# Graph attention layer: norm, ReLU, QKV projections, adjacency-masked softmax, residual add

A Trainium2 kernel in Tile, and a series of changes to it. Each change is traced through the code, then its result is given.

The 128 graphs are handled in 32 groups of four, and each group passes through three slices: `qk0`, `v` and `qk1`. Group 0 uses plain matmuls (`plain_slice`); later groups use 15 products of prepared sums (`slice_z`), each with seven zones that accumulate in four PSUM `pairs` and are collected in SBUF `home` tiles. Side work such as loads, norms, transposes, scores and attention is placed by slot number in `todo`: a plain entry runs behind that slot's matmuls, and a "post" entry runs after its evacuation. Generators in `between` are advanced by `turn` between matmuls. Semaphores come from tracked reads and writes of tiles, so what a read returns is set by the order in which the code issues the accesses.

## The inputs

The reference program's inputs, by name, type and shape:

~~~text
x: float32 [128, 128, 768]
adj: float32 [128, 128, 128]
L0_gnn_Wq: float32 [768, 768]
L0_gnn_bq: float32 [768]
L0_gnn_Wk: float32 [768, 768]
L0_gnn_bk: float32 [768]
L0_gnn_Wv: float32 [768, 768]
L0_gnn_bv: float32 [768]
L0_gnn_beta: float32 []
~~~

## The kernel

This version passes the check below. Parts that the changes do not touch are left out, as marked.

~~~python
import math
from collections import deque
from contextlib import ExitStack
import concourse.bass as bass
import concourse.tile as tile
from concourse import mybir
from concourse.masks import make_identity
from concourse._compat import with_exitstack
F32 = mybir.dt.float32
I32 = mybir.dt.int32
U8 = mybir.dt.uint8
AF = mybir.ActivationFunctionType
ALU = mybir.AluOpType
AX = mybir.AxisListType
P = 128
HEADS = 12
GRP = 4
EPS = 1e-5
MASKED = -9000000000000000.0
SCORE_CAP = 60.0
BIAS_CAP = 20.0
SUM_CAP = 1e15
TINY = 1e-30
# ... lines 24 to 37 left out
):
    nc = tc.nc
    keep = ctx.enter_context(tc.tile_pool(name="keep", bufs=1))
    bad = keep.tile([1, 1], I32, name="bad")
# ... lines 42 to 46 left out
PRODUCTS = (
# ... lines 48 to 50 left out
    ("S10", "T10", "b", (((1, 0), 1),)),
    ("A10", "TX", "d", (((1, 1), -1), ((1, 2), 1))),
    ("S6", "T6", "a", (((0, 0), -1),)),
    ("A00", "B01", "c", (((0, 2), -1),)),
    ("S7", "T7", "b", (((0, 0), 1),)),
    ("A12", "T4", "d", (((1, 0), -1),)),
    ("S14", "B21", "c", (((0, 1), 1),)),
    ("S0", "T0", "a", (((0, 2), 1),)),
    ("A01", "T13", "b", (((0, 1), 1),)),
    ("A02", "T1", "c", (((0, 0), 1),)),
    ("S5", "B22", "a", (((1, 2), 1),)),
    ("S11", "T11", "b", (((1, 1), 1),)),
)
SUMS_A = (
    ("S1", "A10", "A11", -1), ("S9", "A01", "S1", 1), ("S2", "S9", "A00", -1), ("S6", "S2", "A02", 1),
    ("S10", "A11", "A12", 1), ("S7", "A01", "S10", -1), ("S0", "S1", "S6", -1), ("S5", "A12", "S6", -1),
    ("S14", "S7", "A02", 1), ("S11", "A11", "A01", -1),
)
SUMS_B = (
    ("TX", "B02", "B12", 1), ("T9", "-TX", "B01", -1), ("T12", "-TX", "B00", -1),
    ("T11", "B11", "T9", -1), ("T11", "T11", "B21", -1),
    ("T2", "B01", "B02", 1), ("T2", "T2", "B22", 1),
    ("T0", "B00", "B02", 1), ("T6", "T0", "B22", 1), ("T1", "T6", "B20", 1), ("T1", "T1", "B21", -1),
    ("T10", "T0", "B10", 1), ("T10", "T10", "B12", 1), ("T7", "T10", "B21", -1), ("T4", "T10", "B20", -1),
    ("T13", "B11", "T10", -1),
)
PREPARED = (
    (("TX", "T9", "T12", "T11"), ("T9", "T12", "T11", "TX")),
    (("T2",), ("T2", "B01", "B21", "B22")),
    (("T0", "T6", "T1", "T10"), ("T6", "T1", "T0")),
    (("T7", "T4", "T13"), ("T7", "T4", "T13", "T10")),
)
SC_AT = 1
WARM = 13
ZORDER = (1, 0, 3, 5, 2, 7, 10, 6, 11, 13, 4, 9, 14, 8, 12)
QORDER = (4, 0, 1, 8, 2, 3, 5, 6, 7, 10, 9, 11, 13, 12, 14)
LORDER = (1, 4, 0, 8, 5, 2, 10, 3, 6, 7, 13, 9, 11, 12, 14)
ORDER = {"qk0": ZORDER, "v": ZORDER, "qk1": QORDER}
RING = 5
RESIDENT = (3, 7, 10, 14, 18, 22, 25, 29, 33, 37, 40, 44)
SPOT = ("S7", "S0", "S5", "S14", "S11", "S6", "S1", "S9", "S10", "S2")
LAG = {("v", 8): 4, ("v", 12): 5}
ZONES = (5, 1, 2, 3, 4, 0, 6)
LEFT = (6, 2, 1, 4, 3, 5, 0)
RIGHT = (3, 4, 2, 0, 1, 5, 6)
@with_exitstack
def direct(ctx, tc, x, adj, wq, bq, wk, bk, wv, bv, beta, out, bad):
    nc = tc.nc
    B, N, D = x.shape
    HD = D // HEADS
    NC = D // P
    NG = B // GRP
    W = GRP * N
    H2 = W // 2
    VH = D // 2
    VE = HD + 1
    ISCALE = math.sqrt(HD)
    SQ = 32
    NB = P // SQ
    QD = D // NB
    assert N == P and 2 * HD == P and B % GRP == 0 and W == 512 and NC == 6 and GRP == 4
    const = ctx.enter_context(tc.tile_pool(name="const", bufs=1))
    work = ctx.enter_context(tc.tile_pool(name="work", bufs=4))
    stat = ctx.enter_context(tc.tile_pool(name="stat", bufs=4))
    dram = ctx.enter_context(tc.tile_pool(name="dram", bufs=1, space=bass.MemoryType.DRAM))
    psum = ctx.enter_context(tc.tile_pool(name="psum", bufs=1, space=bass.MemoryType.PSUM))
    pairs = deque(psum.tile([P, 2, W], F32, name=f"pair{i}") for i in range(4))
    take, give = pairs.popleft, pairs.append
    xg, xp, A, full, wide, biasT, vt, qk = {}, {}, {}, {}, {}, {}, {}, {}
    RAW = NC * 6 * P
    sbig = const.tile([P, 2 * RAW + 2 * D + 2 * P], F32, name="sbig")
    def flat(lo, hi):
        return sbig[:, lo:hi]
    def block(i):
        return flat(7 * P * i, 7 * P * (i + 1)).rearrange("p (z n) -> p z n", n=P)
    spare = 7 * P * (len(SPOT) + 1)
    half_homes = [flat(spare + i * D // 2, spare + (i + 1) * D // 2) for i in range(2)]
    def home_x(G, r):
        if (G, r) in ((0, 0), (1, 1)):
            t = flat(2 * RAW, 2 * RAW + 2 * D).rearrange("p (m f) -> p m f", f=QD)
        else:
            t = work.tile([P, 2 * NB, QD], F32, tag="x", name=f"x_{G}_{r}", bufs=1)
        xp[G, r] = t
        for g in range(2):
            xg[G, 2 * r + g] = t[:, g * NB:(g + 1) * NB, :]
        return t
    def load_x(G, r):
        home_x(G, r)
        src = x[G * GRP + 2 * r:G * GRP + 2 * r + 2].rearrange("g (b i) (a f) -> a i (g b) f", i=SQ, a=NB)
        for a in range(NB):
            nc.sync.dma_start(xp[G, r][a * SQ:(a + 1) * SQ], src[a])
    home_x(0, 0)
    for g in range(2):
        t = xg[0, g]
        for h, engine in enumerate((nc.sync, nc.scalar)):
            rows = slice(h * HD, (h + 1) * HD)
            engine.dma_start(t[rows].rearrange("p b f -> p (b f)"), x[g, rows])
    spot = 2 * RAW + 2 * D
    ident = flat(spot, spot + P)
    make_identity(nc, ident)
    mean8 = flat(spot + P, spot + 2 * P).rearrange("p (a i) -> p a i", i=SQ)
    nhalf = const.tile([P, 1], F32, name="nhalf")
    nc.gpsimd.memset(nhalf, -0.5)
    ones = const.tile([P, 1], F32, name="ones")
    nc.gpsimd.memset(ones, 1.0)
    masked = const.tile([P, 1], F32, name="masked")
    nc.gpsimd.memset(masked, MASKED)
    beta_s = const.tile([P, 1], F32, name="beta_s")
    NS = 2 * NG + 1
    seen = const.tile([P, NS], F32, name="seen")
    over = const.tile([P, NS + 24], F32, name="over")
    nc.gpsimd.memset(seen, 0.0)
    vring = [const.tile([P, 2 * GRP, VE], F32, name=f"v{i}") for i in range(6)]
    nv = [0]
    wt = {}
    rows_of = {}
    for name, w in (("q", wq), ("k", wk), ("v", wv)):
        rows_of[name] = w.rearrange("(a c j) n -> a j c n", a=NB, j=SQ)
    def load_cols(engine, t, name, at, chunks=slice(0, NC)):
        for a in range(NB):
            engine.dma_start(t[a * SQ:(a + 1) * SQ], rows_of[name][a][:, chunks, at:at + t.shape[-1]])
    def raw_qk(u, t, parts, engines=(nc.sync, nc.sync)):
        v = t.rearrange("p (c i j n) -> p c i j n", c=NC, i=2, j=3)
        for lo, hi in parts:
            for i, name in enumerate(("q", "k")):
                load_cols(engines[i], v[:, :, i, lo:hi].rearrange("p c j n -> p c (j n)"), name, (lo + 3 * u) * P)
        for k in range(3):
            for j in range(3):
                wt[f"qk{u}", f"B{k}{j}"] = v[:, 2 * k:2 * k + 2, :, j]
    def raw_v():
        t = flat(RAW, RAW + NC * 4 * P).rearrange("p (c n) -> p c n", c=NC)
        own = flat(RAW + NC * 4 * P, 2 * RAW).rearrange("p (c n) -> p c n", c=NC)
        load_cols(nc.sync, t, "v", 0)
        load_cols(nc.sync, own, "v", 4 * P)
        for k in range(3):
            for j in range(3):
                b = t[:, :, j * 2 * P:(j + 1) * 2 * P] if j < 2 else own
                wt["v", f"B{k}{j}"] = b[:, 2 * k:2 * k + 2].rearrange("p c (i n) -> p c i n", i=2)
    sequence = [(sl, n) for sl in ("qk0", "v", "qk1") for n in ORDER[sl]]
    resident = {key: const.tile([P, 7, P], F32, name=f"res_{key[0]}_{key[1]}") for key in (sequence[at] for at in RESIDENT)}
    kept, tz = {}, {}
    def quarters(t):
        return t[:, 0:6].rearrange("p (c z) n -> p c z n", c=2)[:, :, 0:2]
    def prepare(sl):
        def home(name):
            n = [i for i, p in enumerate(PRODUCTS) if p[1] == name][0]
            if (sl, n) in resident:
                return resident[sl, n]
            return work.tile([P, 7, P], F32, tag="T", name=f"prep_{sl}_{n}", bufs=RING)
        def rest(n, t, b11, b12, b22):
            nc.vector.tensor_tensor(t[:, 6], b12, b11, ALU.subtract)
            nc.vector.tensor_tensor(t[:, 2], b22, b12, ALU.add)
            nc.gpsimd.tensor_tensor(t[:, 4], t[:, 1], t[:, 6], ALU.add)
            nc.gpsimd.tensor_tensor(t[:, 5], t[:, 0], t[:, 4], ALU.subtract)
            if (sl, n) not in resident:
                k = kept[sl, n] = dram.tile([P, 7, P], F32, name=f"kept_{sl}_{n}")
                nc.sync.dma_start(k, t)
        made = {}
        def sums(name):
            for out, a, b, sign in SUMS_B:
                if out == name:
                    if out not in made:
                        made[out] = home(out)
                    at = [quarters(made[q]) if q in made else wt[sl, q] for q in (a.strip("-"), b)]
                    op = ALU.add if sign > 0 else ALU.subtract
                    if a[0] == "-":
                        nc.vector.scalar_tensor_tensor(quarters(made[out]), at[0], -1.0, at[1], op0=ALU.mult, op1=op)
                    else:
                        nc.vector.tensor_tensor(quarters(made[out]), at[0], at[1], op)
        def finish(name):
            n = [i for i, p in enumerate(PRODUCTS) if p[1] == name][0]
            if name in made:
                t = made[name]
                rest(n, t, t[:, 3], t[:, 4], t[:, 1])
            else:
                t, b = home(name), wt[sl, name]
                for z, c, i in ((3, 1, 0), (0, 0, 0), (1, 0, 1)):
                    nc.scalar.copy(t[:, z], b[:, c, i])
                rest(n, t, b[:, 1, 0], b[:, 1, 1], b[:, 0, 1])
# ... lines 230 to 236 left out
    def order_of(G, sl):
        return LORDER if G == NG - 1 and sl == "qk1" else ORDER[sl]
# ... lines 239 to 241 left out
    def load_T():
        if nt[0] < len(ring):
            G, sl, n = ring[nt[0]]
            nt[0] += 1
            t = tz[G, sl, n] = work.tile([P, 7, P], F32, tag="T", name=f"T_{G}_{sl}_{n}", bufs=RING)
            nc.sync.dma_start(t, kept[sl, n])
# ... lines 248 to 251 left out
    tables = const.tile([P, 1], F32, name="tables")
    loaded = nc.scalar.activation(tables, nhalf, AF.Relu)
    beta_c = const.tile([P, 1], F32, name="beta_c")
    nc.scalar.dma_start(beta_c, beta[None, :].to_broadcast([P, 1]))
    bqk = const.tile([P, 3, NC], F32, name="bqk")
    bqk_rows = work.tile([2 * NC, P], F32, tag="xo", name="bqk_rows", bufs=3)
    nc.scalar.dma_start(bqk_rows[0:NC], bq.rearrange("(c p) -> c p", p=P))
    nc.scalar.dma_start(bqk_rows[NC:2 * NC], bk.rearrange("(c p) -> c p", p=P))
    bv_b = const.tile([P, D], F32, name="bv_b")
    st, pm, rstd, shift = {}, {}, {}, {}
    def stats(G, g):
        if G not in st:
            st[G] = work.tile([P, GRP * NB, nc.vector.BN_STATS_DIM], F32, tag="xo", name=f"st_{G}", bufs=3)
        for b in range(NB):
            nc.vector.bn_stats(st[G][:, g * NB + b, :], xg[G, g][:, b, :])
    def halves(G, lo, hi, n):
        return st[G].rearrange("p b (h m) -> p b h m", h=2)[:, lo:hi, :, n]
    def moments_1(G, lo, hi):
# ... lines 270 to 275 left out
        mean = stat.tile([P, n], F32, tag="mean", name=f"mean_{G}_{lo}", bufs=1)
        nc.vector.tensor_reduce(mean, pm[G, lo][:, 0], AX.X, ALU.add)
        d = stat.tile([P, n, 2], F32, tag="dev", name=f"dev_{G}_{lo}", bufs=1)
# ... lines 279 to 282 left out
    def moments_2(G, lo, hi, mean, d):
        n = hi - lo
        for q in range(0, P, HD):
            nc.tensor.matmul(pm[G, lo][q:q + HD, 1], mean8.rearrange("p a i -> p (a i)")[:, q:q + HD], d,
                             start=True, stop=True)
        ve = stat.tile([P, n], F32, tag="ve", name=f"ve_{G}_{lo}", bufs=1)
        nc.vector.tensor_reduce(ve, pm[G, lo][:, 1], AX.X, ALU.add)
        give(pm[G, lo, "bank"])
        nc.vector.tensor_scalar(ve, ve, -1.0, EPS, op0=ALU.mult, op1=ALU.add)
        r = stat.tile([P, n], F32, tag="rstd", name=f"rstd_{G}_{lo}", bufs=1)
        nc.gpsimd.tensor_tensor(r, ve, nhalf.to_broadcast([P, n]), ALU.pow)
        t = stat.tile([P, n], F32, tag="shift", name=f"shift_{G}_{lo}", bufs=1)
        shifted = nc.gpsimd.tensor_tensor(t, mean, r, ALU.mult)
# ... lines 296 to 298 left out
    rows = {}
    def load_half(G, n):
        g, h = n // 2, n % 2
        if G == 2 or n % 3 == 2:
            t = work.tile([P, VH], F32, tag="adj", name=f"half_{G}_{g}_{h}", bufs=1)
        else:
            t = half_homes[n % 3]
        rows[G, g, h] = t
        nc.sync.dma_start(t, x[G * GRP + g, :, h * VH:(h + 1) * VH])
    def half_stats(G, n):
        g, h = n // 2, n % 2
        if n == 0:
            rows[G] = stat.tile([P, GRP, 2, nc.vector.BN_STATS_DIM], F32, tag="strow", name=f"strow_{G}", bufs=1)
            rows[G, "mv"] = stat.tile([P, GRP, nc.vector.BN_AGGR_DIM], F32, tag="mvrow", name=f"mvrow_{G}", bufs=1)
        nc.vector.bn_stats(rows[G][:, g, h, :], rows.pop((G, g, h)))
        if h:
            nc.vector.bn_aggr(rows[G, "mv"][:, g, :], rows[G][:, g])
    def row_moments(G):
        mv = rows[G, "mv"]
        ve = stat.tile([P, GRP], F32, tag="verow", name=f"verow_{G}", bufs=1)
        nc.vector.tensor_scalar(ve, mv[:, :, 1], EPS, None, op0=ALU.add)
        mean = stat.tile([P, GRP], F32, tag="meanrow", name=f"meanrow_{G}", bufs=1)
        nc.vector.tensor_scalar(mean, mv[:, :, 0], -1.0, None, op0=ALU.mult)
        t = stat.tile([P, 2, GRP], F32, tag="row2", name=f"row2_{G}", bufs=1)
        nc.gpsimd.tensor_tensor(t[:, 0], ve, nhalf.to_broadcast([P, GRP]), ALU.pow)
        nc.gpsimd.tensor_tensor(t[:, 1], mean, t[:, 0], ALU.mult)
        to = stat.tile([P, NB, 2, GRP], F32, tag="block2", name=f"block2_{G}", bufs=1)
        turned = dram.tile([SQ, NB, 2 * GRP], F32, name=f"turned_{G}")
        later(lambda: nc.sync.dma_start(turned.rearrange("i b s -> b i s"), t.rearrange("p s g -> p (s g)")), 5)
        later(lambda: nc.sync.dma_start(to.rearrange("p b s g -> p (b s g)"),
                                        turned.rearrange("i b s -> i (b s)")[None].to_broadcast([NB, SQ, NB * 2 * GRP])), 8)
        for g in range(GRP):
            for b in range(NB):
                rstd[G, g * NB + b], shift[G, g * NB + b] = to[:, b, 0, g:g + 1], to[:, b, 1, g:g + 1]
    def norm(G, g, lo=0, hi=NB):
        for b in range(lo, hi):
            t = xg[G, g][:, b, :]
            n = g * NB + b
            nc.scalar.activation(t, t, AF.Relu, bias=shift[G, n], scale=rstd[G, n])
    def home_A(G, name):
        t = wide[G, name] = work.tile([P, 2 * GRP, P], F32, tag=name, name=f"{name}_{G}", bufs=1 + (name[1] == "0"))
        full[G, name] = t[:, 0:7]
        A[G, name] = t[:, GRP:2 * GRP].rearrange("p (c g) n -> p c (g n)", c=2)
        return A[G, name]
    def to_hT(G, r, k):
        t = home_A(G, f"A{r}{k}")
        src = xp[G, r].rearrange("p m (c j) -> p c m j", c=NC)[:, 2 * k:2 * k + 2]
        return nc.vector.transpose(t.rearrange("p c (m i) -> p c m i", i=SQ), src)
    def sum_acts(G, name):
        _, a, b, sign = [row for row in SUMS_A if row[0] == name][0]
        t = full[G, name] = block(SPOT.index(name))
        nc.vector.tensor_tensor(t, full[G, a], full[G, b], ALU.add if sign > 0 else ALU.subtract)
    def inner(G, name):
        t = wide[G, name]
        e = nc.gpsimd
        e.tensor_tensor(t[:, 0:2], t[:, 7:8].to_broadcast([P, 2, P]), t[:, 5:7], ALU.subtract)
        e.tensor_tensor(t[:, 2], t[:, 6], t[:, 0], ALU.subtract)
        e.tensor_tensor(t[:, 3], t[:, 4], t[:, 2], ALU.subtract)
    def load_adj(G):
        t = work.tile([P, GRP, NB, SQ], F32, tag="adj", name=f"adj_{G}", bufs=1)
        src = adj[G * GRP:(G + 1) * GRP].rearrange("g (b i) (a j) -> a i (g b) j", i=SQ, a=NB)
        for a in range(NB):
            nc.sync.dma_start(t[a * SQ:(a + 1) * SQ].rearrange("p g b j -> p (g b) j"), src[a])
        return t
    turned = {}
    def bias_steps(G):
        raw = turned.pop((G, "raw")).rearrange("p g b j -> p g (b j)")
        t = biasT[G] = work.tile([P, GRP, N], F32, tag="biasT", name=f"biasT_{G}", bufs=2)
        nc.vector.transpose(t, raw)
        nc.scalar.activation(raw, raw, AF.Square, scale=beta_s)
        yield
        nc.vector.tensor_reduce(seen[:, NG + G:NG + G + 1], raw.rearrange("p g n -> p (g n)"), AX.X, ALU.max)
        yield
        nc.vector.tensor_scalar(raw, t, 0.0, 0.0, op0=ALU.is_gt, op1=ALU.is_equal)
        nc.vector.tensor_scalar(t, t, beta_c, BIAS_CAP * ISCALE, op0=ALU.mult, op1=ALU.min)
        yield
        nc.vector.copy_predicated(t, raw.bitcast(I32), masked[:, :, None].to_broadcast([P, GRP, N]))
    banks = {}
    between, deferred, weighing, trailing = deque(), deque(), deque(), deque()
    def later(f, slots=1):
        while len(deferred) < slots:
            deferred.append([])
        deferred[slots - 1].append(f)
    def overdue():
        if deferred:
            for f in deferred.popleft():
                f()
    def turn():
        while between and next(between[0], None) is None:
            between.popleft()
    homes = deque(const.tile([P, 7, P], F32, name=f"home{i}") for i in range(6))
    home_of = {}
    def home_qk(G, sl, r, j, zones=False):
        t = home_of[G, sl, r, j] = homes.popleft()
        return t if zones else t[:, 0:4].rearrange("p (i g) n -> p i (g n)", i=2)
    def leave(*key):
        homes.append(home_of.pop(key))
    def side(G, u, r, j, i, g):
        t = qk[G, f"qk{u}", r, j]
        if t.shape[1] == 2:
            return t[:, i, g * N:(g + 1) * N]
        return t[:, (3, 4, 0, 6)[2 * g + i], :]
    left = {}
    def product_z(G, sl, n):
# ... lines 403 to 411 left out
        for at, z in enumerate(ZONES):
# ... lines 413 to 415 left out
            for q in range(0, P, HD):
                nc.tensor.matmul(p[q:q + HD, at, :], lhs[:, q:q + HD], rhs, start=(first and at % 4 == 0),
                                 stop=True, skip_group_check=True)
            turn()
        if streamed:
            load_T()
        yield
        for (r, j), sign in uses:
            key = (G, sl, r, j)
            op = ALU.add if sign > 0 else ALU.subtract
            if key not in qk:
                left[key] = sum(k == (r, j) for q in PRODUCTS for k, _ in q[3])
                t = qk[key] = home_qk(*key, zones=True)
                if sl == "v":
                    bias = bv_b[:, j * 2 * P:(j + 1) * 2 * P].rearrange("p (i n) -> p i n", i=2)
                    nc.scalar.activation(t[:, 0:5], p[:, 0:5], AF.Copy, scale=float(sign))
                    nc.vector.tensor_tensor(t[:, 5:7], bias, p[:, 5:7], op)
                else:
                    oc = j + 3 * int(sl[2])
                    nc.scalar.activation(t[:, 0:5], p[:, 0:5], AF.Copy, scale=float(sign))
                    for at, of in ((5, 0), (6, 2)):
                        nc.scalar.activation(t[:, at], p[:, at], AF.Identity, bias=bqk[:, of, oc:oc + 1],
                                             scale=float(sign))
            else:
                t = qk[key]
                nc.vector.tensor_tensor(t, t, p[:, 0:7], op)
            left[key] -= 1
            if not left[key]:
                later(lambda r=r, j=j: decode(G, sl, r, j), LAG.get((sl, n), 1))
        if n == mine[-1]:
            give(banks.pop(chain))
        yield
    def decode(G, sl, r, j, e=nc.gpsimd):
        t = qk[G, sl, r, j]
        def twice(z):
            return t[:, z:z + 1].to_broadcast([P, 2, P])
# ... lines 452 to 459 left out
        def heads(z):
            return t[:, z].rearrange("p (h d) -> p h d", d=HD)
# ... lines 462 to 470 left out
    def load_xo(G, oc):
        t = xo[G, oc] = work.tile([P, GRP, P], F32, tag="xo", name=f"xo_{G}_{oc}", bufs=3)
        nc.sync.dma_start(t, x[G * GRP:(G + 1) * GRP, :, oc * P:(oc + 1) * P].rearrange("g n d -> n g d"))
    masking = deque()
    def scores(G, u, j):
# ... lines 476 to 486 left out
        def mask():
            e = es[G, oc] = work.tile([P, 2, W], F32, tag="e", name=f"e_{G}_{oc}", bufs=3)
            bias = biasT[G].rearrange("p g n -> p (g n)")[:, None].to_broadcast([P, 2, W])
            nc.vector.scalar_tensor_tensor(e, ps, SCORE_CAP * ISCALE, bias, op0=ALU.min, op1=ALU.add)
            give(ps)
            trailing.append(lambda: nc.scalar.activation(e, e, AF.Exp, scale=1.0 / ISCALE))
        masking.append(mask)
    sums, weighed = {}, {}
    def weigh(G, oc, pa, o):
        n = pa.shape[1]
        if G not in sums:
            sums[G] = stat.tile([P, 6, 2, 2, 4], F32, tag="sm", name=f"sm_{G}", bufs=1)
# ... lines 499 to 509 left out
        def divide():
            for r in range(n):
                for b in range(4):
                    nc.scalar.activation(o[:, r, b, 0:HD], pa[:, r, b, 0:HD], AF.Copy, scale=t[:, 1, r, b:b + 1])
        return divide
    def attend(G, oc, behind=4):
        between.append(attend_steps(G, oc, behind))
# ... lines 517 to 533 left out
        def leave_pair():
            nc.scalar.copy(o.rearrange("p r b e -> p r (b e)"), pair[:, :, 0:4 * VE])
            give(pair)
            later(lambda: trailing.append(weigh(G, oc, o, o)), 2)
        weighing.append(leave_pair)
        def add():
            nc.vector.tensor_tensor(t, t.rearrange("p g (i d) -> p g i d", i=2),
                                    o[:, :, :, 0:HD].rearrange("p r (g i) d -> p (r g) i d", i=2), ALU.add)
        def send():
            nc.sync.dma_start(out[G * GRP:(G + 1) * GRP, :, oc * P:(oc + 1) * P].rearrange("g n d -> n g d"), t)
# ... lines 544 to 547 left out
    def scores_half(G, oc, r):
        u, j = oc // 3, oc % 3
        g0 = G * GRP + 2 * r
        t = xo[G, oc, r] = work.tile([P, 2, P], F32, tag="xo", name=f"xo_{G}_{oc}_{r}", bufs=3)
# ... lines 552 to 560 left out
        e = es[G, oc, r] = work.tile([P, 2, 2, N], F32, tag="e", name=f"e_{G}_{oc}_{r}", bufs=3)
# ... lines 562 to 566 left out
    def attend_half(G, oc, r, late):
        if "o" not in left:
            left["o"] = work.tile([P, 2 * NB, QD], F32, tag="x", name="o_last", bufs=1).rearrange("p m f -> p (m f)")
            left["at"] = 0
        o = left["o"][:, left["at"]:left["at"] + 2 * P].rearrange("p (b d) -> p b d", d=HD)
        left["at"] += 2 * P
        bank = take()
        pa = bank[:, 0, 0:4 * VE].rearrange("p (b e) -> p b e", e=VE)
        for i in range(2):
            for g in range(2):
                h = 2 * oc + i
                for q in range(0, P, HD):
                    nc.tensor.matmul(pa[q:q + HD, 2 * g + i, :], es[G, oc, r][:, i, g, q:q + HD],
                                     vt[G, "v", r, h // 4][:, 4 * g + h % 4, :], start=True, stop=True)
        t = xo[G, oc, r]
        g0 = G * GRP + 2 * r
        def send():
            nc.sync.dma_start(out[g0:g0 + 2, :, oc * P:(oc + 1) * P].rearrange("g n d -> n g d"), t)
        if not late:
            weigh(G, oc, pa[:, None], o[:, None])()
            give(bank)
            nc.vector.tensor_add(t, t, o.rearrange("p (b j) d -> p b (j d)", j=2))
            send()
            return
        at = NS + 8 * (oc - 3)
        m = stat.tile([P, 2, 4], F32, tag="smhalf", name=f"sm_{G}_{oc}_{r}", bufs=3)
        nc.vector.tensor_scalar(m[:, 0], pa[:, :, HD], TINY, None, op0=ALU.max)
        nc.vector.reciprocal(m[:, 1], m[:, 0])
        for b in range(2):
            nc.scalar.activation(o[:, b], pa[:, b, 0:HD], AF.Copy, scale=m[:, 1, b:b + 1])
        nc.vector.tensor_scalar(over[:, at:at + 4], pa[:, :, HD], SUM_CAP, None, op0=ALU.is_ge)
        nc.vector.tensor_scalar(over[:, at + 4:at + 8], pa[:, :, HD], 1.0 / SUM_CAP, None, op0=ALU.is_le)
        for b in range(2, 4):
            to = t[:, b // 2, (b % 2) * HD:(b % 2 + 1) * HD]
            nc.vector.scalar_tensor_tensor(to, pa[:, b, 0:HD], m[:, 1, b:b + 1], to, op0=ALU.mult, op1=ALU.add)
        give(bank)
        nc.vector.tensor_add(t[:, 0], t[:, 0], o[:, 0:2].rearrange("p j d -> p (j d)"))
        send()
    def trail():
        while trailing:
            trailing.popleft()()
    def behind_product(at, todo):
        pending = [masking.popleft() for _ in range(len(masking))]
        for f in todo.get(at, ()):
            f()
        for f in pending:
            f()
        while weighing:
            weighing.popleft()()
        overdue()
    def run(products, todo):
        for at, steps in enumerate(products):
            next(steps)
            behind_product(at, todo)
            next(steps)
            trail()
            for f in todo.get((at, "post"), ()):
                f()
    def slice_z(G, sl, todo):
        run([product_z(G, sl, n) for n in order_of(G, sl)], todo)
    def plain_slice(G, sl, todo, rows=(0, 1)):
        n = 0
        row0 = None
        for r in rows:
            for j in range(3):
                row0 = last if (r, j) == (1, 0) and sl == "qk0" else row0
                bank = take()
                p = bank[:, :, 0:H2]
                parts = (slice(0, N), slice(N, H2)) if sl == "qk0" and r == j == 0 else (slice(0, H2),)
                for at, k in [(at, k) for at in parts for k in range(3)]:
                    a, b = A[G, f"A{r}{k}"], wt[sl, f"B{k}{j}"]
                    for i in range(2):
                        for c in range(2):
# ... lines 640 to 642 left out
                            for q in range(0, P, HD) if sl == "qk1" else (slice(0, P),):
                                q = slice(q, q + HD) if sl == "qk1" else q
                                with ExitStack() as behind:
                                    if sl == "qk0" and r == 1:
                                        behind.enter_context(tc.issue_after(row0.ins))
                                    last = nc.tensor.matmul(p[q, i, at], lhs[:, q], rhs, start=(k == 0 and c == 0),
                                                            stop=(c == 1), skip_group_check=True)
                            turn()
                    if at is not parts[-1]:
                        if k == 2:
                            with tc.issue_after(last.ins):
                                second()
                        continue
                    if k == 2:
                        if sl == "v":
                            t = vt[G, sl, r, j] = vring[nv[0] % len(vring)]
                            nv[0] += 1
                            bias = bv_b[:, j * 2 * P:(j + 1) * 2 * P].rearrange("p (h d) -> p h d", d=HD)
                            nc.vector.tensor_tensor(
                                t.rearrange("p (g h) e -> p g h e", g=2)[:, :, :, 0:HD],
                                bias[:, None, :, :].to_broadcast([P, 2, 4, HD]),
                                p.rearrange("p g (h d) -> p g h d", d=HD), ALU.add)
                        else:
                            t = qk[G, sl, r, j] = home_qk(G, sl, r, j)
                            oc = j + 3 * int(sl[2])
                            for i in range(2):
                                nc.scalar.activation(t[:, i, :], p[:, i, :], AF.Identity, bias=bqk[:, i, oc:oc + 1])
                        give(bank)
                    behind_product(n, todo)
                    trail()
                    for f in todo.get((n, "post"), ()):
                        f()
                    n += 1
    raw_v()
    nc.sync.dma_start(bv_b, bv[None, :].to_broadcast([P, D]))
    turned[0, "raw"] = load_adj(0)
    first = {}
    def rows_1(g, h):
        t = xg[0, g].rearrange("p b f -> p (b f)")
        if not h:
            first["st", g] = stat.tile([P, 2, nc.vector.BN_STATS_DIM], F32, tag="strow_0", name=f"strow0_{g}", bufs=2)
# ... lines 684 to 690 left out
        mv = stat.tile([P, nc.vector.BN_AGGR_DIM], F32, tag="mvrow_0", name=f"mvrow0_{g}", bufs=2)
        nc.vector.bn_aggr(mv, s)
        ve = stat.tile([P, 1], F32, tag="verow_0", name=f"verow0_{g}", bufs=2)
        first["ve"] = nc.vector.tensor_scalar(ve, mv[:, 1:2], EPS, None, op0=ALU.add)
        r = stat.tile([P, 1], F32, tag="rsrow", name=f"rsrow_{g}", bufs=2)
        nc.gpsimd.tensor_tensor(r, ve, nhalf, ALU.pow)
        return mv, r
    def rows_2(g, mv, r):
        v = xg[0, g].rearrange("p b (c j) -> p c b j", c=NC)
        for k in range(3):
            if not k:
                first["rows", g] = work.tile([P, 3, 2, P], F32, tag="e", name=f"rows_{g}", bufs=3)
# ... lines 703 to 722 left out
    def second():
# ... lines 724 to 731 left out
        fold = work.tile([P, SQ], F32, tag="xo", name="fold", bufs=3)
# ... lines 733 to 737 left out
    def half(step):
        if step == 0:
            for g in range(2, GRP):
                stats(0, g)
        elif step == 1:
            first["got"] = moments_1(0, 2 * NB, 4 * NB)
        else:
            first["pool"] = moments_2(0, 2 * NB, 4 * NB, *first["got"])
            for g in range(2, GRP):
                norm(0, g)
            for k in range(3):
                first["dve"] = to_hT(0, 1, k)
    def behind_rows(f, *args):
        with tc.issue_after(first["dve"].ins):
            return f(*args)
    def after(f, *args):
        with tc.issue_after(first["dve"].ins), tc.issue_after(first["pool"].ins):
            return f(*args)
    def halve_bias():
        b = bv_b.rearrange("p (j i n) -> p j i n", j=3, i=2)
        nc.gpsimd.tensor_tensor(b[:, :, 1], b[:, :, 1], b[:, :, 0], ALU.subtract)
    def add_raw(G):
        turned[G, "raw"] = load_adj(G)
    todo, steps, mom = {}, {}, []
    def then(at, f, *args):
        todo.setdefault(at, []).append(lambda: f(*args))
    def bias(G, *at):
        def go():
            if G not in steps:
                steps[G] = bias_steps(G)
            next(steps[G], None)
        for n in at:
            then(n, go)
    def attention(G, u, at):
        for n, j in at:
            then(n - 3, load_xo, G, 3 * u + j)
            then((n, "post"), attend, G, 3 * u + j, 5)
    def at_slots(f, G, slots):
        for at, names in slots:
            for name in names:
                then(at, f, G, *((int(name[1]), int(name[2])) if f is to_hT else (name,)))
    def turn_act(G, slots):
        for at, name in slots:
            then(at, to_hT, G, int(name[1]), int(name[2]))
            then(at, inner, G, name)
    def sums_at(G, slots):
        for at, name in slots:
            then(at, sum_acts, G, name)
    prep = deque(prepare("qk0") + prepare("v"))
    def step(count):
        for _ in range(count):
            if prep:
                prep.popleft()()
# ... lines 791 to 806 left out
    then(8, lambda: mom.extend(moments_1(1, 0, GRP * NB)))
    then(10, lambda: moments_2(1, 0, GRP * NB, *mom))
    for n in range(18):
        then(n, step, 2 - (n < 4))
    bias(0, 8, 9, 11, 13)
    then((14, "post"), add_raw, 1)
    plain_slice(0, "v", todo)
    todo.clear()
    for n, j in ((1, 0), (2, 1), (3, 2)):
        then((n, "post"), scores, 0, 0, j)
    attention(0, 0, ((11, 2), (13, 1), (15, 0)))
    for n in range(14):
        then(n, step, 2)
    then(1, halve_bias)
    turn_act(1, ((2, "A01"), (3, "A02"), (4, "A00"), (9, "A10"), (10, "A11"), (11, "A12")))
    sums_at(1, ((12, "S1"), (13, "S9"), (14, "S10"), (15, "S2")))
    then(12, homes.append, block(len(SPOT)))
    bias(1, 4, 5, 6, 7)
    for n, at in enumerate((8, 10, 12, 14, 16)):
        then((at, "post"), load_half, 2, n)
    for n, at in enumerate((10, 12, 14, 16)):
        then(at, half_stats, 2, n)
    for n in range(RING):
        then(10 + n, load_T)
    plain_slice(0, "qk1", todo, (1, 0))
    for G in range(1, NG):
# ... lines 833 to 835 left out
        then(3, scores, G - 1, 1, 0)
        then((5, "post"), scores, G - 1, 1, 1)
        attention(G - 1, 1, ((7, 2), (10, 0), (12, 1)))
        if G == 1:
            sums_at(1, ((0, "S6"), (1, "S7"), (2, "S0"), (5, "S5"), (7, "S14"), (9, "S11")))
            then((0, "post"), load_x, 2, 0)
            for n, at in enumerate((0, 2, 4, 6)):
                then(at, half_stats, 2, 4 + n)
                if n:
                    then((at - 2, "post"), load_half, 2, 4 + n)
            then(7, row_moments, 2)
        else:
            sums_at(G, ((0, "S7"), (1, "S0"), (4, "S5"), (7, "S14"), (9, "S11")))
            if more:
                for g in range(2):
                    for h in range(2):
                        then((2 * g + h, "post"), norm, G + 1, g, 2 * h, 2 * h + 2)
                turn_act(G + 1, ((5, "A01"), (6, "A00"), (11, "A02")))
                then((12, "post"), load_x, G + 1, 1)
        slice_z(G, "qk0", todo)
        todo.clear()
        then(0, scores, G, 0, 2)
        then(2, scores, G, 0, 1)
        then(7, scores, G, 0, 0)
        if more:
            then((11, "post"), add_raw, G + 1)
            for g in range(2):
                for h in range(2):
                    then((2 * g + h, "post"), norm, G + 1, g + (G > 1) * 2, 2 * h, 2 * h + 2)
            if G == 1:
                turn_act(2, ((5, "A01"), (6, "A00"), (7, "A02"), (14, "A11")))
                then((8, "post"), load_x, 2, 1)
                for g in range(2, GRP):
                    then((10 + g, "post"), norm, 2, g)
            else:
                turn_act(G + 1, ((6, "A11"),))
            if G + 2 < NG:
                for n, at in enumerate((0, 0, 0, 3, 5, 6, 8, 9)):
                    then((at, "post"), load_half, G + 2, n)
                for n, at in enumerate((3, 5, 6, 8, 9, 11, 12, 13)):
                    then(at, half_stats, G + 2, n)
        slice_z(G, "v", todo)
        todo.clear()
        if not more:
            break
        attention(G, 0, ((3, 2), (7, 1), (10, 0)))
        turn_act(G + 1, ((1, "A10"), (4, "A12")))
        sums_at(G + 1, ((6, "S1"), (7, "S9"), (8, "S2"), (9, "S6"), (10, "S10")))
        bias(G + 1, 0, 2, 4, 5)
        if G + 2 < NG:
            then(5, row_moments, G + 2)
            then((6, "post"), load_x, G + 2, 0)
        slice_z(G, "qk1", todo)
    for at, f, *args in (
        (0, load_xo, 0), (0, load_xo, 1), (0, load_xo, 2), (2, attend, 2), (5, attend, 0), (8, attend, 1),
        (9, scores_half, 3, 1), (10, scores_half, 5, 0), (11, attend_half, 3, 1, False), (12, attend_half, 5, 0, False),
        (12, scores_half, 5, 1), (13, scores_half, 4, 0), (14, attend_half, 5, 1, True),
    ):
        then((at, "post"), f, G, *args)
    slice_z(G, "qk1", todo)
    while deferred:
        overdue()
    scores_half(G, 3, 0)
    scores_half(G, 4, 1)
    attend_half(G, 4, 0, False)
    nc.vector.tensor_scalar(over[:, 0:NS], seen, SUM_CAP, None, op0=ALU.is_ge)
    attend_half(G, 3, 0, True)
    attend_half(G, 4, 1, True)
    pf = take()
    nc.tensor.matmul(pf[0:1, 0, 0:NS + 24], ones, over, start=True, stop=True)
    nc.vector.tensor_reduce(bad, pf[0:1, 0, 0:NS + 24], AX.X, ALU.max)
    ordered.close()
@with_exitstack
def general(ctx, tc, x, adj, wq, bq, wk, bk, wv, bv, beta, out):
    nc = tc.nc
    B, N, D = x.shape
    HD = D // HEADS
    NC = D // P
    VH = D // 2
    SCALE = 1.0 / math.sqrt(HD)
    const = ctx.enter_context(tc.tile_pool(name="gconst", bufs=1))
    work = ctx.enter_context(tc.tile_pool(name="gwork", bufs=2))
    psum = ctx.enter_context(tc.tile_pool(name="gpsum", bufs=1, space=bass.MemoryType.PSUM))
    ident = const.tile([P, P], F32, name="g_ident")
    make_identity(nc, ident)
    nhalf = const.tile([P, 1], F32, name="g_nhalf")
    nc.gpsimd.memset(nhalf, -0.5)
    beta_c = const.tile([P, 1], F32, name="g_beta")
    nc.sync.dma_start(beta_c, beta[None, :].to_broadcast([P, 1]))
    with tc.For_i(0, D, P) as at:
        cols = bass.ds(at, P)
        w_sb = {}
        for name, src in (("wq", wq), ("wk", wk), ("wv", wv)):
            w_sb[name] = work.tile([P, NC, P], F32, tag=name, name=f"g_{name}", bufs=1)
            nc.sync.dma_start(w_sb[name], src[:, cols].rearrange("(c p) d -> p c d", p=P))
        bq_c = work.tile([P, 1], F32, tag="bq", name="g_bq", bufs=1)
        bk_c = work.tile([P, 1], F32, tag="bk", name="g_bk", bufs=1)
        bv_b = work.tile([P, P], F32, tag="bv", name="g_bv", bufs=1)
# ... lines 934 to 936 left out
        with tc.For_i(0, B, 1) as b:
            one = bass.ds(b, 1)
            xg = work.tile([P, D], F32, tag="x", name="g_x")
            nc.sync.dma_start(xg, x[one].rearrange("b n d -> (b n) d"))
            a = work.tile([P, N], F32, tag="a", name="g_a")
            nc.sync.dma_start(a, adj[one].rearrange("b q k -> (b q) k"))
            o = work.tile([P, P], F32, tag="o", name="g_o")
            nc.sync.dma_start(o, x[one, :, cols].rearrange("b n d -> (b n) d"))
            bias = work.tile([P, N], F32, tag="bias", name="g_bias")
            nc.vector.tensor_scalar(bias, a, beta_c, None, op0=ALU.mult)
            kp = work.tile([P, N], U8, tag="kp", name="g_kp")
            nc.vector.tensor_scalar(kp, a, 0.0, None, op0=ALU.is_gt)
            st = work.tile([P, 2, nc.vector.BN_STATS_DIM], F32, tag="st", name="g_st")
            for s in range(2):
                nc.vector.bn_stats(st[:, s, :], xg[:, s * VH:(s + 1) * VH])
            mv = work.tile([P, nc.vector.BN_AGGR_DIM], F32, tag="mv", name="g_mv")
            nc.vector.bn_aggr(mv, st)
            ve = work.tile([P, 1], F32, tag="ve", name="g_ve")
            nc.vector.tensor_scalar(ve, mv[:, 1:2], EPS, None, op0=ALU.add)
            rstd = work.tile([P, 1], F32, tag="rstd", name="g_rstd")
            nc.gpsimd.tensor_tensor(rstd, ve, nhalf, ALU.pow)
            xn = work.tile([P, D], F32, tag="xn", name="g_xn")
            nc.vector.tensor_scalar(xn, xg, mv[:, 0:1], rstd, op0=ALU.subtract, op1=ALU.mult)
            hT = work.tile([P, NC, N], F32, tag="hT", name="g_hT")
            for c in range(NC):
                pt = psum.tile([P, N], F32, tag="pt", name=f"g_pt{c}")
                nc.tensor.transpose(pt, xn[:, c * P:(c + 1) * P], ident)
                nc.scalar.activation(hT[:, c, :], pt, AF.Relu)
            pv = psum.tile([P, P], F32, tag="pv", name="g_pv")
            pq = psum.tile([P, N], F32, tag="pq", name="g_pq")
            pk = psum.tile([P, N], F32, tag="pk", name="g_pk")
# ... lines 968 to 972 left out
            v = work.tile([P, P], F32, tag="v", name="g_v")
            nc.vector.tensor_add(v, pv, bv_b)
            qT = work.tile([P, N], F32, tag="q", name="g_q")
            kT = work.tile([P, N], F32, tag="k", name="g_k")
            nc.vector.tensor_scalar(qT, pq, bq_c, SCALE, op0=ALU.add, op1=ALU.mult)
            nc.scalar.activation(kT, pk, AF.Identity, bias=bk_c)
            for j in range(2):
                r = slice(j * HD, (j + 1) * HD)
                sc = psum.tile([P, N], F32, tag="sc", name=f"g_sc{j}")
                nc.tensor.matmul(sc, qT[r, :], kT[r, :], start=True, stop=True)
                t = work.tile([P, N], F32, tag="t", name=f"g_t{j}")
# ... lines 984 to 986 left out
                nmax = work.tile([P, 1], F32, tag="nmax", name=f"g_nmax{j}")
                nc.vector.tensor_reduce(nmax, t, AX.X, ALU.max, negate=True)
                sm = work.tile([P, 1], F32, tag="sm", name=f"g_sm{j}")
                nc.scalar.activation(t, t, AF.Exp, bias=nmax, accum_out=sm)
                rs = work.tile([P, 1], F32, tag="rs", name=f"g_rs{j}")
                nc.vector.reciprocal(rs, sm)
                pp = psum.tile([P, N], F32, tag="pp", name=f"g_pp{j}")
                nc.tensor.transpose(pp, t, ident)
                pT = work.tile([P, N], F32, tag="pT", name=f"g_pT{j}")
                nc.scalar.copy(pT, pp)
                pa = psum.tile([P, HD], F32, tag="pa", name=f"g_pa{j}")
# ... lines 998 to 1000 left out
_INS = ['x', 'adj', 'L0_gnn_Wq', 'L0_gnn_bq', 'L0_gnn_Wk', 'L0_gnn_bk', 'L0_gnn_Wv', 'L0_gnn_bv', 'L0_gnn_beta']
_OUTS = [((128, 128, 768), 'float32')]
def kernel(**inputs):
# ... lines 1004 to 1010 left out
    for name in _INS:
# ... lines 1012 to 1014 left out
        args.append(nc.dram_tensor(f"in_{name}_dram", a.shape, _mybir.dt.from_np(a.dtype), kind="ExternalInput").ap())
    for i, (shape, dtype) in enumerate(_OUTS):
        dt = _mybir.dt.from_np(_np.dtype(dtype))
        args.append(nc.dram_tensor(f"out_{i}_dram", shape, dt, kind="ExternalOutput").ap())
# ... lines 1019 to 1024 left out
~~~

## The check

Each version is built for the chip and then run in the instruction-level simulator with its race detector on. The run must end, and the outputs must be finite and agree with the reference within bounds. A version can fail by a data race (a PSUM bank conflict among them), a semaphore race, a deadlock, NaN or inf, wrong values, a read of memory that it has not written, or a refusal by the build. The simulator fills memory that was never written with NaN and refuses most reads of bytes that still belong to an earlier tile. Tile gives a tile its slot at its first write; tiles of one tag take their slots in the order in which the code first writes them, while other ready work may be reordered; a deadlock over slots is found when the kernel is built.

## Change 1, to the kernel above

~~~diff
--- before.py
+++ after.py
@@ -428,7 +428,7 @@
                 t = qk[key] = home_qk(*key, zones=True)
                 if sl == "v":
                     bias = bv_b[:, j * 2 * P:(j + 1) * 2 * P].rearrange("p (i n) -> p i n", i=2)
-                    nc.scalar.activation(t[:, 0:5], p[:, 0:5], AF.Copy, scale=float(sign))
+                    nc.scalar.activation(t[:, 0:4], p[:, 0:4], AF.Copy, scale=float(sign))
                     nc.vector.tensor_tensor(t[:, 5:7], bias, p[:, 5:7], op)
                 else:
                     oc = j + 3 * int(sl[2])
~~~

On the first product that lands in a `v` home tile, the ScalarE copy from `p` to `t` now covers zones 0 to 3 instead of 0 to 4. Two things are to be checked: whether `t[:, 5:7]` still receives its bias and product zones, and whether `t[:, 4]` holds this product's zone before the later `tensor_tensor` over all seven zones and `decode` use it.

The `tensor_tensor` into `t[:, 5:7]` is unchanged. It reads `bias`, a two-zone view of `bv_b`, and `p[:, 5:7]`, so zones 5 and 6 are complete.

The copy ends at zone 3, and no other statement of the `sl == "v"` branch writes `t[:, 4]`. Every `v` key is used by at least two products, for instance (1, 0) by "S10" and "A12". The second one runs `nc.vector.tensor_tensor(t, t, p[:, 0:7], op)`, which reads zone 4.

There are seven homes: six `home{i}` tiles and `block(len(SPOT))`. The plain slices use only `t[:, 0:4]` of a home. `homes` is first in, first out, and the block joins at slot 12 of plain `qk1`, behind the tiles. So the six plain `qk1` keys take the tiles, and group 1's first `qk0` key takes the block. That slice fills zone 4 of the block and of five tiles and holds them until the `scores` calls of the `v` slice. The first `v` key gets the sixth tile, whose zone 4 nothing has written, and its accumulation reads those bytes.

Verdict: it reads memory that it has not written, or goes out of bounds.

Result: the version read memory that it had not written, or went out of bounds.

~~~text
RuntimeError: Attempt to read data for sbuf tensor home3_155 (id: 41) accessed memory that's partially uninitialized
~~~

## Change 2, to the kernel above

~~~diff
--- before.py
+++ after.py
@@ -859,16 +859,17 @@
         then(7, scores, G, 0, 0)
         if more:
             then((11, "post"), add_raw, G + 1)
-            for g in range(2):
-                for h in range(2):
-                    then((2 * g + h, "post"), norm, G + 1, g + (G > 1) * 2, 2 * h, 2 * h + 2)
             if G == 1:
+                for g in range(2):
+                    then((2 + g, "post"), norm, 2, g)
                 turn_act(2, ((5, "A01"), (6, "A00"), (7, "A02"), (14, "A11")))
                 then((8, "post"), load_x, 2, 1)
                 for g in range(2, GRP):
                     then((10 + g, "post"), norm, 2, g)
             else:
-                turn_act(G + 1, ((6, "A11"),))
+                for n, at in enumerate((5, 6, 8, 9)):
+                    then((at, "post"), norm, G + 1, 2 + n // 2, n % 2 * 2, n % 2 * 2 + 2)
+                turn_act(G + 1, ((12, "A11"),))
             if G + 2 < NG:
                 for n, at in enumerate((0, 0, 0, 3, 5, 6, 8, 9)):
                     then((at, "post"), load_half, G + 2, n)
~~~

In the `v` slices, the `norm` calls for the next group are regrouped into other slots, and for groups after the first the `A11` turn moves from slot 6 to slot 12. Two things are to be checked: whether every `norm` of an `xg` tile is issued before the `to_hT` that reads it, and whether `A11` is ready before `sum_acts` reads it.

A (n, "post") entry runs before the entries of slot n + 1. For `G == 1`, `norm(2, 0)` and `norm(2, 1)` run after slots 2 and 3, and `to_hT(2, 0, k)` reads `xp[2, 0]` at slots 5, 6 and 7. Graphs 2 and 3 are normed after slots 12 and 13, between `load_x` at (8, "post") and `A11` at slot 14. For later groups the four calls cover graph 2, blocks 0:2 and 2:4, after slots 5 and 6, and graph 3 after 8 and 9. Their `load_x` stood at (12, "post") of the `qk0` slice, and the transpose now comes at slot 12. The factors exist: `row_moments(2)` at `qk0` slot 7 issues its last DMA at slot 14, and later groups' at slot 12 of the preceding `qk1`.

`inner` for `A11` also runs at slot 12. The first sum that reads the new `A11` is "S1", at slot 6 of the following `qk1` slice. The tag has one slot; the last `SUMS_A` row to read the old `A11` is "S11", at slot 9 of the `qk0` slice, earlier than slot 12 of `v`.

Verdict: it passes the check.

Result: the version passed the check.

## Change 3, to the kernel above

~~~diff
--- before.py
+++ after.py
@@ -67,8 +67,8 @@
     ("S14", "S7", "A02", 1), ("S11", "A11", "A01", -1),
 )
 SUMS_B = (
-    ("TX", "B02", "B12", 1), ("T9", "-TX", "B01", -1), ("T12", "-TX", "B00", -1),
-    ("T11", "B11", "T9", -1), ("T11", "T11", "B21", -1),
+    ("TX", "B02", "B12", 1), ("T9", "TX", "B01", -1), ("T12", "TX", "B00", -1),
+    ("T11", "TX", "B01", 1), ("T11", "T11", "B11", 1), ("T11", "T11", "B21", -1),
     ("T2", "B01", "B02", 1), ("T2", "T2", "B22", 1),
     ("T0", "B00", "B02", 1), ("T6", "T0", "B22", 1), ("T1", "T6", "B20", 1), ("T1", "T1", "B21", -1),
     ("T10", "T0", "B10", 1), ("T10", "T10", "B12", 1), ("T7", "T10", "B21", -1), ("T4", "T10", "B20", -1),
~~~

`SUMS_B` now forms `T9` and `T12` from `TX` without negation and builds `T11` from `TX`, `B01`, `B11` and `B21` in three rows. Two things are to be checked: whether `T11` still equals the combination it held before, and whether `T9` and `T12` equal the combinations that the unchanged `PRODUCTS` entries and signs expect.

In the kernel above, `T9` is formed by `scalar_tensor_tensor` as -TX - B01, and `T11` is B11 - T9 - B21, which is TX + B01 + B11 - B21. The new rows form TX + B01, then add `B11`, then subtract `B21`. `sums` walks the rows of one name in order, and `made` already holds `TX`, so `T11` keeps its value.

Without the "-" prefix, `sums` takes the plain `tensor_tensor` path. The row ("T9", "TX", "B01", -1) gives TX - B01, where -TX - B01 stood; ("T12", "TX", "B00", -1) gives TX - B00, where -TX - B00 stood. Neither is the old operand or its negative: each has moved by 2·TX, so no product sign could absorb it, and `PRODUCTS` is unchanged in any case.

`PREPARED` finishes both names, and `finish` finds each among the second entries of `PRODUCTS`, so both are right factors of real products. Nothing else that contains `TX` changes to compensate. Group 0 reads raw `wt` blocks in `plain_slice`; every later group projects with wrong operands, and finite but wrong values reach the output.

Verdict: it gives wrong values.

Result: the version gave wrong values.

~~~text
output 0 (128, 128, 768): relative error 7.803e-01 (under 2e-2 is asked for); farthest at (110, 32, 360): 8.42794132232666 for 0.08918532729148865
~~~

## Change 4, to the kernel above

~~~diff
--- before.py
+++ after.py
@@ -878,7 +878,7 @@
         todo.clear()
         if not more:
             break
-        attention(G, 0, ((3, 2), (7, 1), (10, 0)))
+        attention(G, 0, ((3, 2), (8, 1), (11, 0)))
         turn_act(G + 1, ((1, "A10"), (4, "A12")))
         sums_at(G + 1, ((6, "S1"), (7, "S9"), (8, "S2"), (9, "S6"), (10, "S10")))
         bias(G + 1, 0, 2, 4, 5)
@@ -902,7 +902,7 @@
     attend_half(G, 3, 0, True)
     attend_half(G, 4, 1, True)
     pf = take()
-    nc.tensor.matmul(pf[0:1, 0, 0:NS + 24], ones, over, start=True, stop=True)
+    nc.tensor.matmul(pf[0:1, 0, 0:NS + 24], ones[:, 0:1], over, start=True, stop=True)
     nc.vector.tensor_reduce(bad, pf[0:1, 0, 0:NS + 24], AX.X, ALU.max)
     ordered.close()
 @with_exitstack
~~~

Two `attention` entries in the `qk1` slice move one slot later, and the closing matmul names its stationary operand as `ones[:, 0:1]`. Two things are to be checked: whether the moved `attend` calls find a tile in `pairs` and free their `e` and `xo` slots before later writers need them, and whether `ones[:, 0:1]` matches the one output row of `pf`.

The attends are now queued after slots 3, 8 and 11, and `turn` advances only `between[0]`, seven times a product. The gaps are 35 and 21 turns; the passing kernel had 28 and 21. By `QORDER`, the last printed product of chain "d" is 8, at position 3 (the three products left out come no later than position 4), and "a", "c" and "b" end at 12, 13 and 14. All three are open at positions 8 to 10 and still at 11, so one of four `pairs` serves the attends, with the same occupancy and no smaller gap. After slot 11 another 21 turns follow, where the `qk0` slice leaves its third attend only 14, and three pairs return meanwhile.

`xo` has three slots. The tiles for columns 1 and 0 load at slots 5 and 8; their slots are wanted next by `load_xo` at slots 7 and 9 of the following `qk0` slice, well past both attends. For `e`, the last listed `scores` there is at (5, "post"), with its mask at slot 6, ten products after the third attend was queued.

`ones` has shape [P, 1], so `ones[:, 0:1]` is the whole tile: one stationary column, one row of `pf[0:1, 0, 0:NS + 24]`, 89 columns wide.

Verdict: it passes the check.

Result: the version passed the check.

## Change 5, to the kernel above

~~~diff
--- before.py
+++ after.py
@@ -365,7 +365,7 @@
         raw = turned.pop((G, "raw")).rearrange("p g b j -> p g (b j)")
         t = biasT[G] = work.tile([P, GRP, N], F32, tag="biasT", name=f"biasT_{G}", bufs=2)
         nc.vector.transpose(t, raw)
-        nc.scalar.activation(raw, raw, AF.Square, scale=beta_s)
+        trailing.append(lambda: nc.scalar.activation(raw, raw, AF.Square, scale=beta_s))
         yield
         nc.vector.tensor_reduce(seen[:, NG + G:NG + G + 1], raw.rearrange("p g n -> p (g n)"), AX.X, ALU.max)
         yield
@@ -428,8 +428,8 @@
                 t = qk[key] = home_qk(*key, zones=True)
                 if sl == "v":
                     bias = bv_b[:, j * 2 * P:(j + 1) * 2 * P].rearrange("p (i n) -> p i n", i=2)
+                    nc.vector.tensor_tensor(t[:, 5:7], bias, p[:, 5:7], op)
                     nc.scalar.activation(t[:, 0:5], p[:, 0:5], AF.Copy, scale=float(sign))
-                    nc.vector.tensor_tensor(t[:, 5:7], bias, p[:, 5:7], op)
                 else:
                     oc = j + 3 * int(sl[2])
                     nc.scalar.activation(t[:, 0:5], p[:, 0:5], AF.Copy, scale=float(sign))
~~~

The `Square` activation in `bias_steps` is queued on `trailing` rather than issued at once, and the two first writes of a `v` home tile swap order. Two things are to be checked: whether `trail` issues the `Square` on `raw` before the next step's `tensor_reduce` reads it, and whether the writes to `t[:, 0:5]` and `t[:, 5:7]` are independent of each other.

`bias_steps` issues the transpose that reads `raw` and then appends the `Square` to `trailing`, so the in-place write still comes after that read. A bias step runs from `todo` inside `behind_product`. `run` and `plain_slice` both call `trail()` later in the same slot, and `trail` empties the whole deque. The steps of one group lie in different slots: 8, 9, 11, 13 for group 0, 4 to 7 for group 1, and 0, 2, 4, 5 after that. The `Square` is therefore issued at least one slot boundary before the `tensor_reduce` that reads `raw`. The lambda holds `raw`, which the generator never rebinds.

The two writes of a new `v` home cover zones 5 and 6, and zones 0 to 4. Their sources are `p[:, 5:7]` and `p[:, 0:5]`, and neither reads what the other writes. Zones 4 to 6 share a PSUM bank, four 128-column zones to a bank of 512 floats, but two engines' accesses to one bank of a tile are serialised in either order. The accumulating `tensor_tensor` belongs to a later product and follows both.

Verdict: it passes the check.

Result: the version passed the check.

## Change 6, on top of change 4

~~~diff
--- before.py
+++ after.py
@@ -151,7 +151,7 @@
     mean8 = flat(spot + P, spot + 2 * P).rearrange("p (a i) -> p a i", i=SQ)
     nhalf = const.tile([P, 1], F32, name="nhalf")
     nc.gpsimd.memset(nhalf, -0.5)
-    ones = const.tile([P, 1], F32, name="ones")
+    ones = const.tile([P, P], F32, name="ones")
     nc.gpsimd.memset(ones, 1.0)
     masked = const.tile([P, 1], F32, name="masked")
     nc.gpsimd.memset(masked, MASKED)
@@ -169,14 +169,22 @@
     def load_cols(engine, t, name, at, chunks=slice(0, NC)):
         for a in range(NB):
             engine.dma_start(t[a * SQ:(a + 1) * SQ], rows_of[name][a][:, chunks, at:at + t.shape[-1]])
+    def name_raw(u, v):
+        for k in range(3):
+            for j in range(3):
+                wt[f"qk{u}", f"B{k}{j}"] = v[:, 2 * k:2 * k + 2, :, j]
     def raw_qk(u, t, parts, engines=(nc.sync, nc.sync)):
         v = t.rearrange("p (c i j n) -> p c i j n", c=NC, i=2, j=3)
         for lo, hi in parts:
             for i, name in enumerate(("q", "k")):
                 load_cols(engines[i], v[:, :, i, lo:hi].rearrange("p c j n -> p c (j n)"), name, (lo + 3 * u) * P)
-        for k in range(3):
-            for j in range(3):
-                wt[f"qk{u}", f"B{k}{j}"] = v[:, 2 * k:2 * k + 2, :, j]
+        name_raw(u, v)
+    def raw_qk1_piece(at):
+        v = flat(0, RAW).rearrange("p (c i n) -> p c i n", c=NC, i=2)
+        a, i = at // 2, at % 2
+        nc.sync.dma_start(v[a * SQ:(a + 1) * SQ, :, i], rows_of[("q", "k")[i]][a][:, :, 3 * P:6 * P])
+        if not at:
+            name_raw(1, flat(0, RAW).rearrange("p (c i j n) -> p c i j n", c=NC, i=2, j=3))
     def raw_v():
         t = flat(RAW, RAW + NC * 4 * P).rearrange("p (c n) -> p c n", c=NC)
         own = flat(RAW + NC * 4 * P, 2 * RAW).rearrange("p (c n) -> p c n", c=NC)
@@ -299,7 +307,7 @@
     rows = {}
     def load_half(G, n):
         g, h = n // 2, n % 2
-        if G == 2 or n % 3 == 2:
+        if n % 3 == 2:
             t = work.tile([P, VH], F32, tag="adj", name=f"half_{G}_{g}_{h}", bufs=1)
         else:
             t = half_homes[n % 3]
@@ -313,7 +321,7 @@
         nc.vector.bn_stats(rows[G][:, g, h, :], rows.pop((G, g, h)))
         if h:
             nc.vector.bn_aggr(rows[G, "mv"][:, g, :], rows[G][:, g])
-    def row_moments(G):
+    def row_moments(G, first=5, then=8):
         mv = rows[G, "mv"]
         ve = stat.tile([P, GRP], F32, tag="verow", name=f"verow_{G}", bufs=1)
         nc.vector.tensor_scalar(ve, mv[:, :, 1], EPS, None, op0=ALU.add)
@@ -324,9 +332,9 @@
         nc.gpsimd.tensor_tensor(t[:, 1], mean, t[:, 0], ALU.mult)
         to = stat.tile([P, NB, 2, GRP], F32, tag="block2", name=f"block2_{G}", bufs=1)
         turned = dram.tile([SQ, NB, 2 * GRP], F32, name=f"turned_{G}")
-        later(lambda: nc.sync.dma_start(turned.rearrange("i b s -> b i s"), t.rearrange("p s g -> p (s g)")), 5)
+        later(lambda: nc.sync.dma_start(turned.rearrange("i b s -> b i s"), t.rearrange("p s g -> p (s g)")), first)
         later(lambda: nc.sync.dma_start(to.rearrange("p b s g -> p (b s g)"),
-                                        turned.rearrange("i b s -> i (b s)")[None].to_broadcast([NB, SQ, NB * 2 * GRP])), 8)
+                                        turned.rearrange("i b s -> i (b s)")[None].to_broadcast([NB, SQ, NB * 2 * GRP])), then)
         for g in range(GRP):
             for b in range(NB):
                 rstd[G, g * NB + b], shift[G, g * NB + b] = to[:, b, 0, g:g + 1], to[:, b, 1, g:g + 1]
@@ -365,7 +373,7 @@
         raw = turned.pop((G, "raw")).rearrange("p g b j -> p g (b j)")
         t = biasT[G] = work.tile([P, GRP, N], F32, tag="biasT", name=f"biasT_{G}", bufs=2)
         nc.vector.transpose(t, raw)
-        nc.scalar.activation(raw, raw, AF.Square, scale=beta_s)
+        trailing.append(lambda: nc.scalar.activation(raw, raw, AF.Square, scale=beta_s))
         yield
         nc.vector.tensor_reduce(seen[:, NG + G:NG + G + 1], raw.rearrange("p g n -> p (g n)"), AX.X, ALU.max)
         yield
@@ -428,8 +436,8 @@
                 t = qk[key] = home_qk(*key, zones=True)
                 if sl == "v":
                     bias = bv_b[:, j * 2 * P:(j + 1) * 2 * P].rearrange("p (i n) -> p i n", i=2)
+                    nc.vector.tensor_tensor(t[:, 5:7], bias, p[:, 5:7], op)
                     nc.scalar.activation(t[:, 0:5], p[:, 0:5], AF.Copy, scale=float(sign))
-                    nc.vector.tensor_tensor(t[:, 5:7], bias, p[:, 5:7], op)
                 else:
                     oc = j + 3 * int(sl[2])
                     nc.scalar.activation(t[:, 0:5], p[:, 0:5], AF.Copy, scale=float(sign))
@@ -648,6 +656,10 @@
                                     last = nc.tensor.matmul(p[q, i, at], lhs[:, q], rhs, start=(k == 0 and c == 0),
                                                             stop=(c == 1), skip_group_check=True)
                             turn()
+                    if sl == "v" and k == 0:
+                        for i in range(2):
+                            nc.tensor.matmul(p[:, i], ones[0:1], bv_b[0:1, j * 2 * P:(j + 1) * 2 * P], start=False,
+                                             stop=True, skip_group_check=True)
                     if at is not parts[-1]:
                         if k == 2:
                             with tc.issue_after(last.ins):
@@ -657,11 +669,8 @@
                         if sl == "v":
                             t = vt[G, sl, r, j] = vring[nv[0] % len(vring)]
                             nv[0] += 1
-                            bias = bv_b[:, j * 2 * P:(j + 1) * 2 * P].rearrange("p (h d) -> p h d", d=HD)
-                            nc.vector.tensor_tensor(
-                                t.rearrange("p (g h) e -> p g h e", g=2)[:, :, :, 0:HD],
-                                bias[:, None, :, :].to_broadcast([P, 2, 4, HD]),
-                                p.rearrange("p g (h d) -> p g h d", d=HD), ALU.add)
+                            nc.scalar.copy(t.rearrange("p (g h) e -> p g h e", g=2)[:, :, :, 0:HD],
+                                           p.rearrange("p g (h d) -> p g h d", d=HD))
                         else:
                             t = qk[G, sl, r, j] = home_qk(G, sl, r, j)
                             oc = j + 3 * int(sl[2])
~~~

The plain `v` slice adds its bias by a matmul of `ones` with `bv_b`, `load_half` uses `half_homes` for group 2 too, `Square` moves to `trailing`, and helpers are added. Two things are to be checked: whether the bias matmul accumulates exactly once into each started half of `p`, and whether `half_homes` overlaps no bytes of `xp[1, 1]` that a later `to_hT` still reads.

The plain `v` slice has one part, so the new block runs once per (r, j), at `k == 0`, with one matmul per `i`. Each `p[:, i]` lies in its own bank, already started by the `k == 0 and c == 0` matmul, so its bits are set and, as the Trainium skill's PSUM page states, a matmul that does not clear them adds. The operands are 1 by 128 and 1 by 256: every row gains the bias once. `halve_bias` comes only in plain `qk1`.

`RAW` is 4608, so `xp[1, 1]` is columns 9216 to 10752 of `sbig`. `spare` is 9856, which puts `half_homes` at 9856 to 10240 and 10240 to 10624, inside it. In plain `qk1`, `load_half(2, 0)` runs at (8, "post") and `load_half(2, 1)` at (10, "post"), while `to_hT(1, 1, k)` reads at slots 9, 10 and 11.

All three transposes therefore take group 2's rows in parts of blocks 3 to 5, and `A12` in blocks 5 and 6 as well. These blocks belong to graphs 6 and 7. The accesses are ordered through one tile, so nothing races; those graphs' projections are wrong.

Verdict: it gives wrong values.

Result: the version gave wrong values.

~~~text
output 0 (128, 128, 768): relative error 3.328e-02 (under 2e-2 is asked for); farthest at (7, 105, 208): 0.3092365264892578 for -2.0127391815185547
~~~

## Change 7, to the kernel above

~~~diff
--- before.py
+++ after.py
@@ -299,7 +299,7 @@
     rows = {}
     def load_half(G, n):
         g, h = n // 2, n % 2
-        if G == 2 or n % 3 == 2:
+        if n % 3 == 2:
             t = work.tile([P, VH], F32, tag="adj", name=f"half_{G}_{g}_{h}", bufs=1)
         else:
             t = half_homes[n % 3]
@@ -313,7 +313,7 @@
         nc.vector.bn_stats(rows[G][:, g, h, :], rows.pop((G, g, h)))
         if h:
             nc.vector.bn_aggr(rows[G, "mv"][:, g, :], rows[G][:, g])
-    def row_moments(G):
+    def row_moments(G, first=5, then=8):
         mv = rows[G, "mv"]
         ve = stat.tile([P, GRP], F32, tag="verow", name=f"verow_{G}", bufs=1)
         nc.vector.tensor_scalar(ve, mv[:, :, 1], EPS, None, op0=ALU.add)
@@ -324,9 +324,9 @@
         nc.gpsimd.tensor_tensor(t[:, 1], mean, t[:, 0], ALU.mult)
         to = stat.tile([P, NB, 2, GRP], F32, tag="block2", name=f"block2_{G}", bufs=1)
         turned = dram.tile([SQ, NB, 2 * GRP], F32, name=f"turned_{G}")
-        later(lambda: nc.sync.dma_start(turned.rearrange("i b s -> b i s"), t.rearrange("p s g -> p (s g)")), 5)
+        later(lambda: nc.sync.dma_start(turned.rearrange("i b s -> b i s"), t.rearrange("p s g -> p (s g)")), first)
         later(lambda: nc.sync.dma_start(to.rearrange("p b s g -> p (b s g)"),
-                                        turned.rearrange("i b s -> i (b s)")[None].to_broadcast([NB, SQ, NB * 2 * GRP])), 8)
+                                        turned.rearrange("i b s -> i (b s)")[None].to_broadcast([NB, SQ, NB * 2 * GRP])), then)
         for g in range(GRP):
             for b in range(NB):
                 rstd[G, g * NB + b], shift[G, g * NB + b] = to[:, b, 0, g:g + 1], to[:, b, 1, g:g + 1]
@@ -428,7 +428,7 @@
                 t = qk[key] = home_qk(*key, zones=True)
                 if sl == "v":
                     bias = bv_b[:, j * 2 * P:(j + 1) * 2 * P].rearrange("p (i n) -> p i n", i=2)
-                    nc.scalar.activation(t[:, 0:5], p[:, 0:5], AF.Copy, scale=float(sign))
+                    nc.scalar.activation(t[:, 0:4], p[:, 0:4], AF.Copy, scale=float(sign))
                     nc.vector.tensor_tensor(t[:, 5:7], bias, p[:, 5:7], op)
                 else:
                     oc = j + 3 * int(sl[2])
~~~

`load_half` now uses `half_homes` for group 2 as well, `row_moments` takes its delays as parameters, and the first `v` copy covers zones 0 to 3. Two things are to be checked: whether group 2's writes to `half_homes` come after the last `to_hT` read of `xp[1, 1]` in shared `sbig` bytes, and whether `t[:, 4]` is written before the accumulating `tensor_tensor` reads it.

`xp[1, 1]` is columns 9216 to 10752 of `sbig`, and `half_homes` start at `spare`, 9856, inside it. In plain `qk1`, `load_half(2, 0)` writes the first home at (8, "post") and `load_half(2, 1)` the second at (10, "post"), while `to_hT(1, 1, k)` reads at slots 9 to 11. This is a fault: graphs 6 and 7 get group 2's rows. The accesses are ordered and the values finite, so it shows only when outputs are compared. `row_moments` is still called with `G` alone, so its delays stay 5 and 8.

The `v` branch now writes zones 0 to 3, 5 and 6 of a new home, and `tensor_tensor(t, t, p[:, 0:7], op)` of the key's next product reads zone 4. The plain slices use `t[:, 0:4]` only. Six plain `qk1` keys take the six `home{i}` tiles, and the block that joins at slot 12 goes to group 1's first `qk0` key. That slice fills zone 4 of the block and five tiles and keeps them. The first `v` key of group 1 gets the sixth tile, and its accumulation reads a zone never written, which stops the run before any output comparison.

Verdict: it reads memory that it has not written, or goes out of bounds.

Result: the version read memory that it had not written, or went out of bounds.

~~~text
RuntimeError: Attempt to read data for sbuf tensor home3_155 (id: 41) accessed memory that's partially uninitialized
~~~
